# A change to a kernel

A Trainium2 kernel in raw Bass. Each change is traced through the code before it is run; then its result is given, and at the end why.

## The inputs

From the reference program:

~~~python
kernel_name = 'mk_adaln_attn_ffn_d1_seqx_r4_40bc87'
~~~

The reference program's inputs, by name, type and shape:

~~~text
x: float32 [64, 64, 1024]
cond_128: float32 [64, 128]
fside_S_0: float32 [64]
L0_cond_W0: float32 [128, 128]
L0_cond_b0: float32 [128]
L0_cond_W1: float32 [128, 128]
L0_cond_b1: float32 [128]
L0_cond_W2: float32 [128, 8]
L0_cond_b2: float32 [8]
L0_cond_weight: float32 [8, 64, 64, 1]
L0_cond_bias_k: float32 [8, 64]
L0_attn_Wq: float32 [1024, 32, 32]
L0_attn_bq: float32 [32, 32]
L0_attn_Wk: float32 [1024, 32, 1]
L0_attn_bk: float32 [32, 1]
L0_attn_Wv: float32 [1024, 32, 1]
L0_attn_bv: float32 [32, 1]
L0_cond2_weight: float32 [64, 16, 9]
L0_cond2_c_weight: float32 [64, 128]
L0_ffn_packed_weight: uint8 [512, 1024]
L0_ffn_scale: float32 []
L0_ffn_zero_point: float32 []
L0_ffn_bias: float32 [1024]
~~~

## The kernel

This version passes the check below. Parts that the changes do not touch are left out, as marked.

~~~python
import concourse.bass as bass
from concourse import mybir
from contextlib import ExitStack
F32 = mybir.dt.float32
F32R = mybir.dt.float32r
I32 = mybir.dt.int32
U8 = mybir.dt.uint8
U16 = mybir.dt.uint16
ALU = mybir.AluOpType
ACT = mybir.ActivationFunctionType
AX = mybir.AxisListType
P = 128
B, S, D = 64, 64, 1024
DH, NH = 32, 32
KE = 8
R = D // P
G, CG = 4, 16
TAPS, PAD = 9, 4
UB = 4
TU = 2
UT = UB * S
TN = UB // TU
NU = B // UB
NT = NU * TU
SLOTS = 16
SLICES = P // KE
W3 = 3 * DH
MW = P + 1
HALF = D // 2
ZLIM = 1000.0
NXT = 2
NXN = 3
NZ = 7
NP = NU + 1
AT = {}
NCOLS = 0
for _name, _n in (("cond", B), ("w0", P), ("w1", P), ("w2", KE), ("b0", 1), ("b1", 1), ("cbias", G), ("scale", 1), ("zero", 1), ("own", 4), ("b2", KE), ("mixb", P), ("brow", W3)):
    AT[_name] = slice(NCOLS, NCOLS + _n)
    NCOLS += _n
def block_program(nc, xt_in, xc_in, cols, mix_w, wq, wvk, conv_w, ctx_w, packed_t, xn_in, bias_in, out):
    ctx = ExitStack()
    with ctx:
        def sb(name, shape, dt=F32):
            return ctx.enter_context(nc.sbuf_tensor(name, shape, dt))
        def ps(name):
            return ctx.enter_context(nc.psum_tensor(name, [P, 512], F32))
        def sem(name):
            return ctx.enter_context(nc.semaphore(name))
# ... lines 49 to 54 left out
        c_lo = sb("c_lo", [P, UB, G, MW], F32R)
        w3 = sb("w3", [P, R, W3])
        z_own = sb("z_own", [P, 3, TU, W3])
        qkv_bias = sb("qkv_bias", [P, TU, W3])
        prob = sb("prob", [P, TU, DH, DH])
        k_sb = sb("k_sb", [P, TU, DH])
        k_max = sb("k_max", [P, TU])
        k_min = sb("k_min", [P, TU])
        top2 = sb("top2", [P, TU, DH])
        den = sb("den", [P, TU, DH])
        rden = sb("rden", [P, TU, DH])
        o_sb = sb("o_sb", [P, 2, TU, DH])
        o_first = sb("o_first", [P, TU, P + 2])
        u_sb = sb("u_sb", [P, 2, UB * P])
        u_hi = sb("u_hi", [P, 2, R, UT], F32R)
        u_lo = sb("u_lo", [P, 2, R, UT], F32R)
        w_ffn = sb("w_ffn", [P, R, D], F32R)
        cw = sb("cw", [P, 2, G, P])
        cw_hi = sb("cw_hi", [P, 2, G, P], F32R)
        cw_lo = sb("cw_lo", [P, 2, G, P], F32R)
        mix_t = sb("mix_t", [P, NT, 2, S])
        packed = sb("packed", [P, R, HALF], U8)
        low4 = sb("low4", [P, R, HALF], U8)
        rest_hi = sb("rest_hi", [P, P], F32R)
        rest_lo = sb("rest_lo", [P, P], F32R)
        ident = sb("ident", [P, P])
        ones = sb("ones", [P, P])
        cols_sb = sb("cols_sb", [P, NCOLS])
        cond_sb, w0_sb, w1_sb, w2_sb, b0_sb, b1_sb, cbias_sb, sc, zero, own, b2_all, mixb_all, brow_all = (
            cols_sb[:, at] for at in AT.values())
        b2_sb = b2_all[0:B, :]
        mixb_sb = mixb_all[0:KE, :]
        brow_sb = brow_all[0:NH, :]
        att = sb("att", [B, 2, KE])
        att_s = sb("att_s", [B, 3])
        mix_bias = sb("mix_bias", [P, NT])
        u_bias = sb("u_bias", [P, G, B])
        cbs = sb("cbs", [P, G])
        zp = sb("zp", [P, 5])
        zi = sb("zi", [P, 1], I32)
        flag = sb("flag", [1, 2], I32)
        bias3 = sb("bias3", [P, W3])
        early = u_sb[:, :, :].rearrange("p i t -> p (i t)")
        ctx_sb = early[:, 0:G * P].rearrange("p (g o) -> p g o", g=G)
        att_r = early[0:B, G * P:G * P + P].rearrange("b (q k) -> b q k", k=KE)
        h_sb = early[:, 5 * P:6 * P].rearrange("p (n b) -> p n b", n=2)
        att_t = early[:, 6 * P:8 * P].rearrange("p (s b) -> p s b", s=4)
        wq_home = [xt[:, 1, :, :].rearrange("p r t -> p (r t)")] + [xn[:, c, :, :].rearrange("p t l -> p (t l)") for c in range(3)]
        sel = o_c[:, :, :, :, :].rearrange("p i n g d -> p (i n g d)").rearrange("p (q r c) -> p q r c", r=R, c=CG)
        z_late = low4[:, :, :].rearrange("p r q -> p (r q)").bitcast(F32)[:, 0:4 * TU * W3].rearrange("p (a t w) -> p a t w", a=4, t=TU)
        wvk_home = prob[:, 1, 0:16, :].rearrange("p (r q) e -> p r (q e)", r=R)
        mixw = prob[:, 0, 0:8, :].rearrange("p d e -> p (d e)").rearrange("p (q i) -> p q i", i=S)
        p_f = [ps("p_f0"), ps("p_f1")]
        p_conv = [ps("p_conv0"), ps("p_conv1")]
        p_ut = [ps("p_ut0"), ps("p_ut1")]
        p_sm = [ps("p_sm0"), ps("p_sm1")]
        p_mixed = p_ut + p_f
        def qkv(a):
            return p_sm[a % 2][:, 0:TU * W3].rearrange("p (t w) -> p t w", t=TU)
        def z_ps(a):
            if a in (2, 3):
                return p_f[1][:, 0:TU * W3]
            if a in (5, 6):
                return p_sm[1][:, TU * W3:2 * TU * W3]
            return p_sm[a % 2 if a < NZ else (Z_AT[a] + 3) % 2][:, TU * W3:2 * TU * W3]
        def z_sb(a):
            return z_own[:, a % NZ, :, :] if a % NZ < 3 else z_late[:, a % NZ - 3, :, :]
        def top(a):
            return p_sm[a % 2][:, TU * W3:TU * W3 + TU * DH].rearrange("p (t d) -> p t d", t=TU)
        def num(a):
            return p_sm[a % 2][:, TU * W3 + TU * DH:TU * W3 + 2 * TU * DH].rearrange("p (t d) -> p t d", t=TU)
        def o_val(k):
            if k < TU:
                return o_first[:, k, 1:P + 1].rearrange("p (d j) -> p d j", j=4)[:, :, 0]
            return o_sb[:, (k // TU) % 2, k % TU, :]
        def copies(p, g):
            return ((p_f[0], p_ut[0], p_ut[1], p_f[0]), (p_f[0], p_sm[0]) * 2)[p][g][:, 0:TN * MW].rearrange("p (n m) -> p n m", n=TN)
        def col3(a):
            return p_sm[a % 2][:, 4 * W3:5 * W3]
        o_dram = nc.dram_tensor("o_dram", [NU, UT, DH], F32).ap()
        s_small = sem("s_small")
        s_mw = sem("s_mw")
        s_wq = [sem(f"s_wq{i}") for i in range(6)]
        s_wvk = sem("s_wvk")
        s_w3vk = sem("s_w3vk")
        s_cw = sem("s_cw")
        s_ctx = sem("s_ctx")
        s_pk = sem("s_pk")
        s_x = [sem(f"s_xt{i}") for i in range(NXT)]
        s_xn = [sem(f"s_xn{i}") for i in range(NXN)]
        s_bias = sem("s_bias")
        s_xc = [sem(f"s_xcl{i}") for i in range(2)]
        s_out = [sem(f"s_out{i}") for i in range(NXN)]
        s_ow = sem("s_ow")
        s_oc = [sem(f"s_oc{i}") for i in range(2)]
        s_ident = sem("s_ident")
        s_ones = sem("s_ones")
        s_oz = sem("s_oz")
        s_sel = sem("s_sel")
        s_rep = sem("s_rep")
        s_cwh = sem("s_cwh")
        s_cwl = sem("s_cwl")
        s_pe0 = sem("s_pe0")
        s_act0 = sem("s_act0")
        s_att = sem("s_att")
        s_mixb = sem("s_mixb")
        s_b3 = sem("s_b3")
        s_mixed = sem("s_mixed")
        s_mixt = sem("s_mixt")
        s_mixz = sem("s_mixz")
        s_w3 = sem("s_w3")
        s_col = sem("s_col")
        s_colc = sem("s_colc")
        s_zp = sem("s_zp")
        s_cbs = sem("s_cbs")
        s_flag = sem("s_flag")
        s_rest = sem("s_rest")
        s_nib = sem("s_nib")
        s_wf = sem("s_wf")
        s_wfp = sem("s_wfp")
        s_cb = sem("s_cb")
        s_ub = sem("s_ub")
        s_z = sem("s_z")
        s_zc = sem("s_zc")
        s_mix = sem("s_mix")
        s_qb = sem("s_qb")
        s_qkv = sem("s_qkv")
        s_top = sem("s_top")
        s_score = sem("s_score")
        s_sub = sem("s_sub")
        s_exp = sem("s_exp")
        s_den = sem("s_den")
        s_pv = sem("s_pv")
        s_num = sem("s_num")
        s_rden = sem("s_rden")
        s_o = sem("s_o")
        s_xo = sem("s_xo")
        s_xb = sem("s_xb")
        s_add = sem("s_add")
        s_edge = sem("s_edge")
        s_ch = sem("s_ch")
        s_cl = sem("s_cl")
        s_cl1 = sem("s_cl1")
        s_conv = sem("s_conv")
        s_u = sem("s_u")
        s_ut = sem("s_ut")
        s_uh = sem("s_uh")
        s_ul = sem("s_ul")
        s_f = sem("s_f")
        s_res = sem("s_res")
        block = ctx.enter_context(nc.Block())
        Z_AT = {7: 1, 8: 2, 9: 3, 10: 4, 11: 6, 12: 7, 13: 9, 14: 10, 15: 11}
        def unit_at(d):
            return [v for v in Z_AT if Z_AT[v] == d][0]
        def z_before(a):
            return max([a + 1] + [NZ] * (a >= 3) + [v + 1 for v in Z_AT if Z_AT[v] <= a - 3])
        def unit_of(p):
            return max(p - 1, 0)
        def batches(p):
            return range(TN * p, TN * p + TN) if p < TU else range(UB)
        def added(p, g):
            return G * p + g + 1 if p <= TU else 3 * G + 3 * (G * (p - 3) + g + 1)
        def lowered(p, g):
            return G * p + g + 1 if p < TU else G * p + g - 1
        def rows_of(v, p, g):
            n = batches(p)
            return v[:, n[0]:n[-1] + 1, g, :]
        def columns(v, p):
            return v[:, 0:len(batches(p)) * P]
        def ut_view(v, p, g):
            n = batches(p)
            return v[:, unit_of(p) % 2, :, n[0] * S:n[-1] * S + S].rearrange("p r (n g c) -> p g n r c", n=len(n), g=G)[:, g, :, :, :]
        def weights(nibble, half):
            return w_ffn[:, :, 512 * half:512 * half + 512].rearrange("p r (q e) -> p r q e", e=2)[:, :, :, nibble]
        @block.sync
        def _(eng):
            def load_x(u):
                if u >= NXT:
                    eng.wait_ge(s_z, u - NXT + 1)
                eng.dma_start(xt[:, u % NXT, :, :], xt_in[u]).then_inc(s_x[u % NXT], 16)
            def load_n(u):
                if u >= NXN:
                    eng.wait_ge(s_out[u % NXN], 32 * (u // NXN))
                eng.dma_start(xn[:, u % NXN, :, :], xn_in[u].rearrange("t p l -> p t l")).then_inc(s_xn[u % NXN], 16)
            def load_c(u):
                if u >= 2:
                    eng.wait_ge(s_cl, lowered(u - 1, G - 1))
                eng.dma_start(xc[:, u % 2, :, :, :], xc_in[u]).then_inc(s_xc[u % 2], 16)
            def store(k):
                u, t = k // TU, k % TU
                eng.wait_ge(s_res, 2 * k + 2)
                eng.dma_start(out[u, t], xn[:, u % NXN, t, :]).then_inc(s_out[u % NXN], 16)
            def save_o(a, t):
                eng.wait_ge(s_o, TU * a + t + 1)
                eng.dma_start(o_dram[a, t * P:(t + 1) * P, :], o_sb[:, a % 2, t, :]).then_inc(s_ow, 16)
            def spread_o(a):
                eng.wait_ge(s_ow, 32 * a)
                eng.wait_ge(s_add, added(max(a - 1, 1), G - 1))
                for r in range(R if a > 1 else R // 2):
                    eng.dma_start(o_c[r * CG:(r + 1) * CG, a % 2, :, :, :].rearrange("c n g d -> c (n g) d"),
                                  o_dram[a].rearrange("(k c) d -> c k d", c=CG)).then_inc(s_oc[a % 2], 16)
            def load_bias():
                eng.dma_start(bias_n[:, :], bias_in).then_inc(s_bias, 16)
            def load_packed():
                eng.dma_start(packed[:, :, :], packed_t).then_inc(s_pk, 16)
            def load_conv_weights():
                eng.dma_start(cw[:, :, :, :], conv_w).then_inc(s_cw, 16)
            def load_context():
                eng.dma_start(ctx_sb[:, :, :], ctx_w).then_inc(s_ctx, 16)
            def load_wq(n, r, c, at):
                eng.dma_start(wq_home[c][:, at:at + len(r) * D], wq[:, r[0]:r[-1] + 1, :]).then_inc(s_wq[n], 16)
            eng.dma_start(cols_sb[:, :], cols).then_inc(s_small, 16)
# ... lines 267 to 318 left out
            for i in range(5, NU + 2):
                d = i - 2
                if i < NU:
                    save_o(i, 0)
                    save_o(i, 1)
                if i - 3 in Z_AT.values() and unit_at(i - 3) + 2 < NU:
                    load_x(unit_at(i - 3) + 2)
                if i < NU:
# ... lines 327 to 338 left out
            for n in range(NXN):
                eng.wait_ge(s_out[n], 32 * len(range(n, NU, NXN)) + (16 if n == (NU - 1) % NXN else 0))
        @block.gpsimd
        def _(eng):
# ... lines 343 to 349 left out
            def add_o(p, g):
# ... lines 351 to 354 left out
                if g == 0:
                    eng.wait_ge(s_xc[b % 2], 16 * (b // 2 + 1))
                    eng.wait_ge(s_oc[b % 2], 16 * R * ((b + 1) // 2))
                else:
                    eng.wait_ge(s_add, added(p, g - 1))
                eng.tensor_tensor(x4[:, :, :, 0:3], x4[:, :, :, 0:3], o.unsqueeze(3).broadcast_to([P, UB, DH, 3]), ALU.add).then_inc(s_add, 1)
                if p == TU:
                    return
                eng.tensor_tensor(x4[0:64, :, :, 3], x4[0:64, :, :, 3], o[0:64], ALU.add).then_inc(s_add, 1)
                eng.wait_ge(s_add, added(p, g) - 2)
                eng.tensor_tensor(x0[64:P, :, :, 0], x0[64:P, :, :, 0], o[64:P], ALU.add).then_inc(s_add, 1)
            def c_low(p, g):
                if p >= TU:
                    eng.wait_ge(s_add, added(p, min(g + 1, G - 1)))
                eng.wait_ge(s_ch, G * p + g + 1)
                if p >= TU:
                    eng.wait_ge(s_conv, G * (p - 1) + g + 1)
                eng.tensor_tensor(rows_of(c_lo, p, g), rows_of(xc[:, unit_of(p) % 2, :, :, :], p, g),
                                  rows_of(c_hi, p, g).bitcast(F32), ALU.subtract).then_inc(s_cl, 1)
            def x_bias(k):
                u = k // TU
                if k % TU == 0 and u:
                    eng.wait_ge(s_add, added(u + 1, G - 1))
                eng.wait_ge(s_xn[u % NXN], 16 * (u // NXN + 1))
                if k == 0:
                    eng.wait_ge(s_bias, 16)
                x = xn[:, u % NXN, k % TU, :]
                eng.tensor_tensor(x, x, bias_n[:, :], ALU.add).then_inc(s_xb, 1)
            def x_o(k):
                u, t = k // TU, k % TU
                eng.wait_ge(s_xb, k + 1)
                eng.wait_ge(s_o, k + 1)
                runs = xn[:, u % NXN, t, :].rearrange("p (d e) -> p d e", d=DH)
                eng.tensor_tensor(runs, runs, o_val(k).unsqueeze(2).broadcast_to([P, DH, D // DH]), ALU.add).then_inc(s_xo, 1)
            def quarter_of_weights():
                eng.wait_ge(s_nib, 1)
                eng.wait_ge(s_zp, 5)
                eng.tensor_scalar(weights(0, 1), low4[:, :, 256:512], zp[:, 4:5], None, ALU.add).then_inc(s_wfp, 1)
            def split_conv_weights():
                eng.wait_ge(s_cw, 16)
                eng.tensor_copy(cw_hi[:, :, :, :], cw[:, :, :, :]).then_inc(s_cwh, 1)
                eng.wait_ge(s_cwh, 1)
                eng.tensor_tensor(cw_lo[:, :, :, :], cw[:, :, :, :], cw_hi[:, :, :, :].bitcast(F32), ALU.subtract).then_inc(s_cwl, 1)
# ... lines 398 to 459 left out
        def _(eng):
            eng.dma_start(mixw, mix_w).then_inc(s_mw, 16)
            for n, bias in enumerate((b0_sb, b1_sb)):
                eng.wait_ge(s_pe0, n + 1)
                eng.activation(h_sb[:, n, :], p_sm[0][:, 64 * n:64 * n + 64], ACT.Gelu, bias=bias).then_inc(s_act0, 1)
            eng.wait_ge(s_att, 2)
            eng.activation(att[:, 1, :], att[:, 0, :], ACT.Exp, scale=-1.0, bias=att_s[:, 0:1], accum_out=att_s[:, 1:2]).then_inc(s_act0, 1)
            eng.wait_ge(s_wvk, 16)
            eng.activation(w3[:, :, DH:W3], wvk_home, ACT.Copy).then_inc(s_w3vk, 1)
            for j in range(4):
                eng.wait_ge(s_mixed, j + 1)
# ... lines 471 to 476 left out
            def convert_weights(half, part):
                eng.wait_ge(s_nib, half + 1)
                eng.wait_ge(s_zp, 5)
                eng.activation(weights(half, part), (low4, packed)[half][:, :, 256 * part:256 * part + 256], ACT.Identity, bias=zp[:, 4:5]).then_inc(s_wf, 1)
            def z_copy(a):
                eng.wait_ge(s_z, a + 1)
                if a >= NZ:
                    eng.wait_ge(s_mix, a - NZ + 1)
                if a == 0:
                    for t in range(TU):
                        ins = eng.activation(z_sb(0)[:, t, :], p_conv[t][:, 0:W3], ACT.Copy)
                    ins.then_inc(s_zc, 1)
                else:
                    eng.activation(z_sb(a).rearrange("p t w -> p (t w)"), z_ps(a), ACT.Copy).then_inc(s_zc, 1)
            def exp(a, t):
                eng.wait_ge(s_sub, TU * a + t + 1)
                flat = prob[:, t, :, :].rearrange("p d e -> p (d e)")
                eng.activation(flat, flat, ACT.Exp, scale=float(DH) ** -0.5).then_inc(s_exp, 1)
            def c_high(p, g):
                eng.wait_ge(s_add, added(p, g))
                if p == TU and g == 0:
                    eng.wait_ge(s_edge, 2)
                if p >= TU:
                    eng.wait_ge(s_conv, G * (p - 1) + g + 1)
                eng.activation(rows_of(c_hi, p, g), rows_of(xc[:, unit_of(p) % 2, :, :, :], p, g), ACT.Copy).then_inc(s_ch, 1)
            def u_copy(p, g):
                eng.wait_ge(s_conv, G * p + g + 1)
                if G * p + g >= 2:
                    eng.wait_ge(s_ut, G * p + g - 1)
                else:
                    eng.wait_ge(s_ub, G)
                for i, n in enumerate(batches(p)):
                    bat = UB * unit_of(p) + n
                    ins = eng.activation(u_sb[:, g % 2, i * P:(i + 1) * P], p_conv[g % 2][:, i * P:(i + 1) * P], ACT.Identity,
                                         bias=u_bias[:, g, bat:bat + 1], scale=sc)
                ins.then_inc(s_u, 1)
            def u_high(p, g):
                eng.wait_ge(s_ut, G * p + g + 1)
                b = unit_of(p)
                if b >= 2:
                    eng.wait_ge(s_f, 4 * (b - 1))
                eng.activation(ut_view(u_hi, p, g), columns(p_ut[g % 2], p).rearrange("p (n r c) -> p n r c", n=len(batches(p)), r=R), ACT.Copy).then_inc(s_uh, 1)
            def bias_of_u():
                eng.wait_ge(s_cb, 1)
                eng.wait_ge(s_cbs, 1)
                for g in range(G):
                    eng.activation(u_bias[:, g, :], p_ut[0][:, B * g:B * g + B], ACT.Identity, bias=cbs[:, g:g + 1], scale=sc).then_inc(s_ub, 1)
            def load_x6():
                eng.wait_ge(s_z, 5)
                eng.dma_start(xt[:, 0, :, :], xt_in[6]).then_inc(s_x[0], 16)
            def spread_half():
                eng.wait_ge(s_ow, 32)
                eng.wait_ge(s_add, TU * G)
                for r in range(R // 2, R):
                    eng.dma_start(o_c[r * CG:(r + 1) * CG, 1, :, :, :].rearrange("c n g d -> c (n g) d"),
                                  o_dram[1].rearrange("(k c) d -> c k d", c=CG)).then_inc(s_oc[1], 16)
            eng.wait_ge(s_ident, 2)
            eng.activation(sel[:, :, :, :], ident[:, :].rearrange("p (q c) -> p q c", c=CG).unsqueeze(2).broadcast_to([P, TN * G, R, CG]), ACT.Copy).then_inc(s_sel, 1)
            z_copy(0)
            convert_weights(0, 0)
            exp(0, 0)
            exp(0, 1)
            bias_of_u()
            z_copy(1)
            convert_weights(1, 0)
            c_high(0, 0)
            convert_weights(1, 1)
            c_high(0, 1)
            c_high(0, 2)
            u_copy(0, 0)
            u_high(0, 0)
            u_copy(0, 1)
            c_high(0, 3)
            z_copy(2)
            u_high(0, 1)
            c_high(1, 0)
            exp(1, 0)
            u_copy(0, 2)
            exp(1, 1)
            u_copy(0, 3)
            u_high(0, 2)
            c_high(1, 1)
            z_copy(3)
            c_high(1, 2)
            u_copy(1, 0)
            u_high(0, 3)
            z_copy(4)
            c_high(1, 3)
            u_copy(1, 1)
            spread_half()
            load_x6()
            u_high(1, 0)
            u_copy(1, 2)
            exp(2, 0)
            c_high(2, 0)
            z_copy(5)
            c_high(2, 1)
            u_high(1, 1)
            exp(2, 1)
            c_high(2, 2)
            u_copy(1, 3)
            u_copy(2, 0)
            c_high(2, 3)
            u_high(1, 2)
            z_copy(6)
            u_high(1, 3)
            u_copy(2, 1)
            u_copy(2, 2)
            u_high(2, 0)
            u_high(2, 1)
            u_copy(2, 3)
            u_high(2, 2)
            u_high(2, 3)
            z_copy(7)
            exp(3, 0)
            c_high(3, 0)
            exp(3, 1)
            c_high(3, 1)
            c_high(3, 2)
            u_copy(3, 0)
            u_copy(3, 1)
            u_copy(3, 2)
            c_high(3, 3)
            u_high(3, 0)
            u_high(3, 1)
            u_copy(3, 3)
            u_high(3, 2)
            u_high(3, 3)
            c_high(4, 0)
            exp(4, 0)
            z_copy(8)
            c_high(4, 1)
            c_high(4, 2)
            exp(4, 1)
            u_copy(4, 0)
            c_high(4, 3)
            u_copy(4, 1)
            u_high(4, 0)
            u_copy(4, 2)
            u_high(4, 1)
            u_copy(4, 3)
            u_high(4, 2)
            exp(5, 0)
            u_high(4, 3)
            for p in range(5, NP):
                a = unit_of(p) + 1
                c_high(p, 0)
                if a < NU:
                    exp(a, 1)
                c_high(p, 1)
                c_high(p, 2)
                if p - 2 in Z_AT.values():
                    z_copy(unit_at(p - 2))
                c_high(p, 3)
                u_copy(p, 0)
                u_copy(p, 1)
                u_high(p, 0)
                u_high(p, 1)
                u_copy(p, 2)
                u_copy(p, 3)
                u_high(p, 2)
# ... lines 638 to 641 left out
        def _(eng):
            eng.wait_ge(s_small, 16)
            eng.wait_ge(s_pe0, 3)
            eng.scalar_tensor_tensor(out=att[:, 0, :], in0=p_sm[0][0:B, 128:128 + KE], scalar=-1.0, in1=b2_sb, op0=ALU.mult, op1=ALU.subtract).then_inc(s_att, 1)
            eng.wait_ge(s_att, 1)
            eng.tensor_reduce(att_s[:, 0:1], att[:, 0, :], AX.X, ALU.min).then_inc(s_att, 1)
# ... lines 648 to 651 left out
            eng.wait_ge(s_pe0, 4)
            eng.tensor_tensor(att_t[:, :, :], p_sm[0][:, 192:192 + B].unsqueeze(1).broadcast_to([P, 4, B]),
                              own.unsqueeze(2).broadcast_to([P, 4, B]), ALU.mult).then_inc(s_att, 1)
            def sum_heads(n, r, c, at):
                eng.wait_ge(s_wq[n], 16)
                eng.tensor_reduce(w3[:, r[0]:r[-1] + 1, 0:DH],
                                  wq_home[c][:, at:at + len(r) * D].rearrange("p (t d h) -> p t d h", t=len(r), h=NH),
                                  AX.X, ALU.add).then_inc(s_w3, len(r))
            sum_heads(0, (0, 1), 0, 0)
            eng.wait_ge(s_pe0, 5)
            eng.tensor_copy(bias3[:, :], p_sm[1][:, 0:W3]).then_inc(s_b3, 1)
            eng.wait_ge(s_pe0, 6)
            for h in range(2):
                eng.tensor_copy(mix_bias[h * S:h * S + S, :], p_sm[0][h * S:h * S + S, 256 + h:256 + B:2]).then_inc(s_mixb, 1)
            sum_heads(1, (2, 3), 1, 0)
            eng.tensor_scalar(zp[:, 1:2], zero, ZLIM, -ZLIM, ALU.min, ALU.max).then_inc(s_zp, 1)
            eng.tensor_scalar(cbs[:, :], cbias_sb, sc, None, ALU.mult).then_inc(s_cbs, 1)
            eng.wait_ge(s_zp, 1)
# ... lines 670 to 685 left out
            def down(v):
                return v.unsqueeze(2).broadcast_to([P, DH, DH])
            def along(v):
                return v.unsqueeze(1).broadcast_to([P, DH, DH])
            def bias_of_qkv(a):
                if a == 0:
                    eng.wait_ge(s_col, 1)
                for t in range(TU):
                    eng.scalar_tensor_tensor(out=qkv_bias[:, t, :], in0=col3(a if a else 1), scalar=mix_bias[:, TU * a + t:TU * a + t + 1],
                                             in1=bias3[:, :], op0=ALU.mult, op1=ALU.add).then_inc(s_qb, 1)
                if a == 0:
                    eng.tensor_copy(col3(0), col3(1)).then_inc(s_colc, 1)
            def softmax_top(a):
# ... lines 699 to 701 left out
                eng.wait_ge(s_qb, TU * (a + 1))
                eng.tensor_tensor(k_sb[:, :, :], qkv(a)[:, :, 2 * DH:W3], qkv_bias[:, :, 2 * DH:W3], ALU.add).then_inc(s_qkv, 1)
                eng.tensor_tensor(qkv(a)[:, :, 0:2 * DH], qkv(a)[:, :, 0:2 * DH], qkv_bias[:, :, 0:2 * DH], ALU.add).then_inc(s_qkv, 1)
                q, k = qkv(a)[:, :, 0:DH], k_sb[:, :, :]
                eng.wait_ge(s_qkv, 2 * a + 1)
                for dst, op in ((k_max, ALU.max), (k_min, ALU.min)):
                    eng.tensor_reduce(dst[:, :], k, AX.X, op).then_inc(s_top, 1)
                eng.wait_ge(s_qkv, 2 * a + 2)
# ... lines 710 to 712 left out
                eng.wait_ge(s_top, 5 * a + 4)
                eng.tensor_tensor(top(a), top(a), top2[:, :, :], ALU.max).then_inc(s_top, 1)
            def score(a, t):
                eng.tensor_tensor(prob[:, t, :, :], down(qkv(a)[:, t, 0:DH]), along(k_sb[:, t, :]), ALU.mult).then_inc(s_score, 1)
            def subtract(a, t):
                eng.wait_ge(s_score, TU * a + t + 1)
                eng.wait_ge(s_top, 5 * a + 5)
                eng.tensor_tensor(prob[:, t, :, :], prob[:, t, :, :], down(top(a)[:, t, :]), ALU.subtract).then_inc(s_sub, 1)
            def sum_exp(a, t):
                eng.wait_ge(s_exp, TU * a + t + 1)
                eng.tensor_reduce(den[:, t, :], prob[:, t, :, :], AX.X, ALU.add).then_inc(s_den, 1)
            def times_v(a, t):
                eng.wait_ge(s_den, TU * a + t + 1)
                eng.tensor_tensor(prob[:, t, :, :], prob[:, t, :, :], along(qkv(a)[:, t, DH:2 * DH]), ALU.mult).then_inc(s_pv, 1)
            def sum_v(a, t):
                eng.wait_ge(s_pv, TU * a + t + 1)
                eng.tensor_reduce(num(a)[:, t, :], prob[:, t, :, :], AX.X, ALU.add).then_inc(s_num, 1)
            def divide(a, t):
# ... lines 731 to 734 left out
                if a == 0:
                    eng.wait_ge(s_oz, 1)
                    eng.tensor_tensor(o_first[:, t, 1:P + 1].rearrange("p (d j) -> p d j", j=4), num(0)[:, t, :].unsqueeze(2).broadcast_to([P, DH, 4]),
                                      rden[:, t, :].unsqueeze(2).broadcast_to([P, DH, 4]), ALU.mult).then_inc(s_o, 1)
                    return
                if a >= 3:
                    eng.wait_ge(s_xo, TU * (a - 1))
                    eng.wait_ge(s_ow, 32 * (a - 2))
                eng.tensor_tensor(o_val(k), num(a)[:, t, :], rden[:, t, :], ALU.mult).then_inc(s_o, 1)
            def add_first(p, g):
                if p == 0 and g == 0:
                    eng.wait_ge(s_xc[0], 16)
                eng.wait_ge(s_rep, G * p + g + 1)
                x = rows_of(xc[:, 0, :, :, :], p, g)
                eng.tensor_tensor(x, copies(p, g), x, ALU.add).then_inc(s_add, 1)
            def add_edges():
                eng.wait_ge(s_xc[1], 16)
                eng.wait_ge(s_oc[1], 16 * R)
                for rows, at in ((slice(0, 64), 1), (slice(64, P), 0)):
                    x = xc[rows, 1, :, :, at:at + P].rearrange("p n g (d j) -> p n g d j", j=4)[:, :, :, :, 3 * at]
                    eng.tensor_tensor(x, x, o_c[rows, 1, :, :, :], ALU.add).then_inc(s_edge, 1)
            def c_low(p, g):
                eng.wait_ge(s_ch, G * p + g + 1)
                eng.wait_ge(s_conv, G * (p - 1) + g + 1)
                eng.tensor_tensor(rows_of(c_lo, p, g), rows_of(xc[:, unit_of(p) % 2, :, :, :], p, g),
                                  rows_of(c_hi, p, g).bitcast(F32), ALU.subtract).then_inc(s_cl1, 1)
            def turn_u(p, g):
                eng.wait_ge(s_u, G * p + g + 1)
                if G * p + g >= 2:
                    eng.wait_ge(s_ul, G * p + g - 1)
                else:
                    eng.wait_ge(s_add, g + 2)
                eng.transpose(columns(p_ut[g % 2], p), columns(u_sb[:, g % 2, :], p)).then_inc(s_ut, 1)
            def u_low(p, g):
                eng.wait_ge(s_uh, G * p + g + 1)
                eng.tensor_tensor(ut_view(u_lo, p, g), columns(p_ut[g % 2], p).rearrange("p (n r c) -> p n r c", n=len(batches(p)), r=R),
                                  ut_view(u_hi, p, g).bitcast(F32), ALU.subtract).then_inc(s_ul, 1)
            def finish(k, half):
                eng.wait_ge(s_f, 2 * k + half + 1)
                if half == 0:
                    eng.wait_ge(s_xo, k + 1)
                    eng.wait_ge(s_xb, k + 1)
                x = xn[:, (k // TU) % NXN, k % TU, 512 * half:512 * half + 512]
                eng.tensor_tensor(x, p_f[half][:, :], x, ALU.add).then_inc(s_res, 1)
            def attend(a, t):
                sum_exp(a, t)
                times_v(a, t)
                sum_v(a, t)
                divide(a, t)
            def scores(a):
                softmax_top(a)
                for t in range(TU):
                    score(a, t)
                    subtract(a, t)
            pairs, low = packed[:, :, :].bitcast(U16), low4[:, :, :].bitcast(U16)
            def low_nibbles():
                eng.wait_ge(s_pk, 16)
                eng.tensor_scalar(low, pairs, 0x0F0F, None, ALU.bitwise_and).then_inc(s_nib, 1)
            def high_nibbles():
                eng.wait_ge(s_nib, 1)
                eng.tensor_scalar(pairs, pairs, 4, 0x0F0F, ALU.logical_shift_right, ALU.bitwise_and).then_inc(s_nib, 1)
# ... lines 796 to 922 left out
            subtract(5, 0)
            turn_u(4, 2)
            finish(5, 0)
            turn_u(4, 3)
            u_low(4, 2)
            u_low(4, 3)
            for i in range(5, NU + 2):
                a, b, d = i, i - 1, i - 2
                if a < NU:
                    score(a, 1)
                    subtract(a, 1)
                finish(TU * d - 1, 1)
                if a < NU:
                    sum_exp(a, 0)
                    sum_exp(a, 1)
                    times_v(a, 0)
                    times_v(a, 1)
                    sum_v(a, 0)
                finish(TU * d, 0)
                if a < NU:
                    divide(a, 0)
                    sum_v(a, 1)
                    divide(a, 1)
                if a + 1 < NU:
                    softmax_top(a + 1)
                if b < NU:
                    turn_u(b + 1, 0)
                    turn_u(b + 1, 1)
                finish(TU * d, 1)
                if b < NU:
                    u_low(b + 1, 0)
                    u_low(b + 1, 1)
                if a + 1 < NU:
                    score(a + 1, 0)
                if b < NU:
                    turn_u(b + 1, 2)
                if a + 1 < NU:
                    subtract(a + 1, 0)
                if b < NU:
                    turn_u(b + 1, 3)
                    u_low(b + 1, 2)
                finish(TU * d + 1, 0)
                if b < NU:
                    u_low(b + 1, 3)
            finish(NT - 1, 1)
        @block.tensor
        def _(eng):
            mm = eng.matmul
            def keep_busy(bank, n):
                for _ in range(n):
                    mm(bank[:, 0:P], ones[:, :], ones[:, :], start=True, stop=True)
            def project(a, t, half=None):
                if t == 0 and not half:
                    eng.wait_ge(s_x[a % NXT], 16 * (a // NXT + 1))
                    if a == 1:
                        eng.wait_ge(s_colc, 1)
                    if a in (3, 6):
                        eng.wait_ge(s_zc, a)
                    if a == 4:
                        eng.wait_ge(s_add, TU * G)
                    if a in (4, 5):
                        eng.wait_ge(s_o, TU * (a - 3))
                    if a >= NZ:
                        eng.wait_ge(s_o, TU * (Z_AT[a] + 2))
                for r in range(R) if half is None else range(4 * half, 4 * half + 4):
                    last = mm(z_ps(a)[:, t * W3:(t + 1) * W3], xt[:, a % NXT, r, t * P:(t + 1) * P], w3[:, r, :], start=(r == 0), stop=(r == R - 1))
                if t == TU - 1 and half != 0:
                    last.then_inc(s_z, 1)
            def mix(a):
                eng.wait_ge(s_zc, a + 1 if a < 2 else 5 if a == 2 else z_before(a))
                if a >= 2:
                    eng.wait_ge(s_o, TU * (a - 1))
                for t in range(TU):
                    last = mm(qkv(a)[:, t, :], mix_t[:, TU * a + t, :, :].rearrange("p h s -> p (h s)"), z_sb(a)[:, t, :], start=True, stop=True)
                last.then_inc(s_mix, 1)
            def conv(p, g):
                if p == 0 and g == 0:
                    eng.wait_ge(s_cwl, 1)
                if G * p + g >= 2:
                    eng.wait_ge(s_u, G * p + g - 1)
                if p == TU and g < 2:
                    eng.wait_ge(s_cl1, g + 1)
                else:
                    eng.wait_ge(s_cl, lowered(p, g))
                n = 0
                for shift in range(2):
                    for w, src in ((cw_hi, c_hi), (cw_hi, c_lo), (cw_lo, c_hi)):
                        last = mm(columns(p_conv[g % 2], p), w[:, shift, g, :], rows_of(src, p, g)[:, :, shift:shift + P], start=(n == 0), stop=(n == 5))
                        n += 1
                last.then_inc(s_conv, 1)
            def product(k, half, r, u, **flags):
                t = k % TU
                return mm(p_f[half][:, :], u[:, (k // TU) % 2, r, t * P:(t + 1) * P], w_ffn[:, r, 512 * half:512 * half + 512], **flags)
            def open_bank(k, half):
                if k:
                    eng.wait_ge(s_res, 2 * k + half - 1)
                elif half == 0:
                    eng.wait_ge(s_add, TU * G - 1)
                else:
                    eng.wait_ge(s_zc, 4)
                product(k, half, 0, u_hi, start=True, stop=False)
            def linear(k, slot):
                half, n = slot // 4, slot % 4
                if slot == 0:
                    if k == 0:
                        eng.wait_ge(s_wf, 2)
                        eng.wait_ge(s_rest, 2)
                    eng.wait_ge(s_ul, G * (k + 1 if k < TU else k // TU + 2))
                    open_bank(k, 0)
                for r in (2 * n, 2 * n + 1):
                    if r:
                        product(k, half, r, u_hi, start=False, stop=False)
                    if r < R - 1:
                        product(k, half, r, u_lo, start=False, stop=False)
                    else:
                        if half == 0:
                            if k == 0:
                                eng.wait_ge(s_wf, 3)
                                eng.wait_ge(s_wfp, 1)
                            open_bank(k, 1)
                            with eng.If(inexact != 0):
                                for q in range(R):
                                    for u in (u_hi, u_lo):
                                        for w in (rest_hi, rest_lo):
                                            for h in range(2):
                                                mm(p_f[h][:, :], u[:, (k // TU) % 2, q, (k % TU) * P:(k % TU) * P + P],
                                                   w[:, :].unsqueeze(1).broadcast_to([P, 4, P]), start=False, stop=False)
                        product(k, half, r, u_lo, start=False, stop=True).then_inc(s_f, 1)
            def context():
                eng.wait_ge(s_ctx, 16)
                for g in range(G):
                    last = mm(p_ut[0][:, B * g:B * g + B], ctx_sb[:, g, :], cond_sb, start=True, stop=True)
                last.then_inc(s_cb, 1)
            def copy_o(p, g):
                if g == 0:
                    eng.wait_ge(s_o, p + 1)
                    if p == 0:
                        eng.wait_ge(s_sel, 1)
                        eng.wait_ge(s_ub, G)
                if p or g == 3:
                    eng.wait_ge(s_add, 1 if p == 0 else max(G, G + g - 1))
                for n in range(TN):
                    for h in range(2):
                        last = mm(copies(p, g)[h * S:h * S + S, n, :], sel[:, n * G + g, 4 * h:4 * h + 4, :].rearrange("p r c -> p (r c)"),
                                  o_first[:, p, h:h + MW], start=True, stop=True)
                last.then_inc(s_rep, 1)
            eng.wait_ge(s_small, 16)
            mm(p_sm[0][:, 0:B], w0_sb, cond_sb, start=True, stop=True).then_inc(s_pe0, 1)
            eng.wait_ge(s_act0, 1)
            mm(p_sm[0][:, B:2 * B], w1_sb, h_sb[:, 0, :], start=True, stop=True).then_inc(s_pe0, 1)
            eng.wait_ge(s_act0, 2)
            mm(p_sm[0][0:B, 128:128 + KE], h_sb[:, 1, :], w2_sb, start=True, stop=True).then_inc(s_pe0, 1)
            eng.wait_ge(s_att, 4)
            eng.wait_ge(s_ident, 2)
            eng.transpose(p_sm[0][:, 192:192 + B], att_r[:, :, :].rearrange("b q k -> b (q k)"), ident[0:B, 0:B]).then_inc(s_pe0, 1)
            eng.wait_ge(s_ones, 1)
            mm(p_sm[1][:, 0:W3], ones[0:NH, :], brow_sb, start=True, stop=True).then_inc(s_pe0, 1)
            eng.wait_ge(s_att, 5)
            eng.wait_ge(s_mw, 16)
            for n in range(4):
                for j in range(4):
                    rows = slice(32 * j, 32 * j + 32)
                    for h in range(2):
                        last = mm(p_mixed[j][h * S:h * S + S, P * n:P * n + P].rearrange("p (s t) -> p s t", s=4), mixw[rows, n, :], att_t[rows, :, h::2],
                                  start=True, stop=True)
                    if n == 3:
                        last.then_inc(s_mixed, 1)
            mm(p_sm[0][:, 256:256 + B], mixb_sb, att_t[0:KE, 0, :], start=True, stop=True).then_inc(s_pe0, 1)
            keep_busy(p_conv[0], 7)
            eng.wait_ge(s_x[0], 16)
            eng.wait_ge(s_w3vk, 1)
            eng.wait_ge(s_b3, 1)
            eng.wait_ge(s_mixb, 2)
            for r in range(R):
                eng.wait_ge(s_w3, r + 1)
                last = mm(col3(1), ones[:, :], w3[:, r, :], start=(r == 0), stop=(r == R - 1))
                if r == R - 1:
                    last.then_inc(s_col, 1)
                for t in range(TU):
                    last = mm(p_conv[t][:, 0:W3], xt[:, 0, r, t * P:(t + 1) * P], w3[:, r, :], start=(r == 0), stop=(r == R - 1))
            last.then_inc(s_z, 1)
            eng.wait_ge(s_colc, 1)
            eng.wait_ge(s_mixt, 8)
            mix(0)
            project(2, 0, 0)
            project(1, 0, 0)
            project(2, 0, 1)
            project(1, 0, 1)
            context()
            project(2, 1, 0)
            project(1, 1, 0)
            project(1, 1, 1)
            eng.wait_ge(s_flag, 1)
            inexact = eng.value_load(flag[0:1, 0:1], min_val=0, max_val=1)
            copy_o(0, 0)
            mix(1)
            copy_o(0, 1)
            project(2, 1, 1)
            copy_o(0, 2)
            conv(0, 0)
            copy_o(0, 3)
            conv(0, 1)
            copy_o(1, 0)
            copy_o(1, 1)
            conv(0, 2)
            conv(0, 3)
            project(3, 0, 0)
            copy_o(1, 2)
            project(3, 0, 1)
            conv(1, 0)
            copy_o(1, 3)
            project(3, 1, 0)
            project(4, 0, 0)
            project(3, 1, 1)
            conv(1, 1)
            project(4, 0, 1)
            project(4, 1, 0)
            project(4, 1, 1)
            conv(1, 2)
            mix(2)
            project(5, 0, 0)
            project(5, 0, 1)
            project(5, 1, 0)
            linear(0, 0)
            linear(0, 1)
            project(5, 1, 1)
            linear(0, 2)
            linear(0, 3)
            linear(0, 4)
            linear(0, 5)
            project(6, 0, 0)
            project(6, 0, 1)
            conv(1, 3)
            conv(2, 0)
            project(6, 1, 0)
            linear(0, 6)
            project(6, 1, 1)
            linear(0, 7)
            conv(2, 1)
            conv(2, 2)
            linear(1, 0)
            mix(3)
            conv(2, 3)
            linear(1, 1)
            linear(1, 2)
            project(7, 0)
            linear(1, 3)
            linear(1, 4)
            linear(1, 5)
            linear(1, 6)
            project(7, 1)
            linear(1, 7)
            mix(4)
            linear(2, 0)
            linear(2, 1)
            linear(2, 2)
            conv(3, 0)
            linear(2, 3)
            linear(2, 4)
            linear(2, 5)
            linear(2, 6)
            linear(2, 7)
            conv(3, 1)
            conv(3, 2)
            project(8, 0)
            project(8, 1)
            linear(3, 0)
            conv(3, 3)
            linear(3, 1)
            linear(3, 2)
            linear(3, 3)
            linear(3, 4)
            linear(3, 5)
            linear(3, 6)
            linear(3, 7)
            conv(4, 0)
            linear(4, 0)
            linear(4, 1)
            linear(4, 2)
            linear(4, 3)
            linear(4, 4)
            linear(4, 5)
            conv(4, 1)
            linear(4, 6)
            mix(5)
            linear(4, 7)
            conv(4, 2)
            linear(5, 0)
            linear(5, 1)
            conv(4, 3)
            linear(5, 2)
            linear(5, 3)
            linear(5, 4)
# ... lines 1216 to 1218 left out
            for d in range(3, NU):
                if d in Z_AT.values():
                    project(unit_at(d), 0)
                    project(unit_at(d), 1)
# ... lines 1223 to 1247 left out
def kernel(**inputs):
# ... lines 1249 to 1251 left out
    def arr(name):
        return np.asarray(inputs[name])
# ... lines 1254 to 1265 left out
    mixb[0:KE] = np.tile(arr("L0_cond_bias_k"), (1, 2))
    brow = np.zeros((P, W3), np.float32)
    brow[0:NH, 0:DH] = arr("L0_attn_bq").T
    brow[0, DH:2 * DH] = arr("L0_attn_bv").reshape(DH)
# ... lines 1270 to 1272 left out
    def rows(v):
        return np.broadcast_to(v.reshape(1, -1), (P, v.size))
    small = {"cond": arr("cond_128").T, "w0": arr("L0_cond_W0"), "w1": arr("L0_cond_W1"), "w2": arr("L0_cond_W2"),
             "b0": arr("L0_cond_b0").reshape(P, 1), "b1": arr("L0_cond_b1").reshape(P, 1),
             "cbias": np.tile(arr("fside_S_0").reshape(G, CG).T, (R, 1)),
# ... lines 1278 to 1294 left out
    for name, a in arrays.items():
        arrays[name] = a = np.ascontiguousarray(a)
        args[name] = nc.dram_tensor(name + "_in", a.shape, mybir.dt.from_np(a.dtype), kind="ExternalInput").ap()
    args["out"] = nc.dram_tensor("out_0", (NU, TU, P, D), F32, kind="ExternalOutput").ap()
# ... lines 1299 to 1302 left out
~~~

## The check

Each version is built for the chip and then run in the instruction-level simulator with its race detector on. The run must end, and the outputs must be finite and agree with the reference within bounds. A version can fail by a data race, a semaphore race, a deadlock, NaN or inf, wrong values, a read of memory that it has not written, or a refusal by the build. The simulator fills memory that was never written with NaN and refuses most reads of bytes that still belong to an earlier tile. The race detector takes semaphore waits and drains, with what follows from them, as order. Queue order serves between TensorE's matmuls and transposes, except in the row-tile case below; on another engine it does not order a compute instruction's write after an earlier compute instruction's read, whatever the distance. It also counts as data races, when nothing orders them, two engines on one PSUM bank and 32-partition quadrant, reads included; two matmuls from different row tiles of one tiling mode into one bank and quadrant; and two Pool instructions in which different Q7 cores both read or both write the same 16 partitions, the cores being counted from each operand's start partition. A wait on an engine's compute instruction covers its earlier compute instructions. Most reads of SBUF or PSUM bytes last written under another tensor's name are refused, padding included.

## Change 1, to the kernel above

~~~diff
--- before.py
+++ after.py
@@ -112,11 +112,9 @@
         def qkv(a):
             return p_sm[a % 2][:, 0:TU * W3].rearrange("p (t w) -> p t w", t=TU)
         def z_ps(a):
-            if a in (2, 3):
+            if 2 <= a < NZ:
                 return p_f[1][:, 0:TU * W3]
-            if a in (5, 6):
-                return p_sm[1][:, TU * W3:2 * TU * W3]
-            return p_sm[a % 2 if a < NZ else (Z_AT[a] + 3) % 2][:, TU * W3:2 * TU * W3]
+            return p_sm[1 if a < NZ else (Z_AT[a] + 3) % 2][:, TU * W3:2 * TU * W3]
         def z_sb(a):
             return z_own[:, a % NZ, :, :] if a % NZ < 3 else z_late[:, a % NZ - 3, :, :]
         def top(a):
@@ -207,7 +205,7 @@
         def unit_at(d):
             return [v for v in Z_AT if Z_AT[v] == d][0]
         def z_before(a):
-            return max([a + 1] + [NZ] * (a >= 3) + [v + 1 for v in Z_AT if Z_AT[v] <= a - 3])
+            return max([a + 1] + [v + 1 for v in Z_AT if Z_AT[v] <= a - 3])
         def unit_of(p):
             return max(p - 1, 0)
         def batches(p):
@@ -561,15 +559,16 @@
             u_copy(1, 0)
             u_high(0, 3)
             z_copy(4)
+            load_x6()
+            z_copy(5)
+            z_copy(6)
             c_high(1, 3)
             u_copy(1, 1)
             spread_half()
-            load_x6()
             u_high(1, 0)
             u_copy(1, 2)
             exp(2, 0)
             c_high(2, 0)
-            z_copy(5)
             c_high(2, 1)
             u_high(1, 1)
             exp(2, 1)
@@ -578,7 +577,6 @@
             u_copy(2, 0)
             c_high(2, 3)
             u_high(1, 2)
-            z_copy(6)
             u_high(1, 3)
             u_copy(2, 1)
             u_copy(2, 2)
@@ -976,12 +974,8 @@
                     eng.wait_ge(s_x[a % NXT], 16 * (a // NXT + 1))
                     if a == 1:
                         eng.wait_ge(s_colc, 1)
-                    if a in (3, 6):
+                    if 3 <= a < NZ:
                         eng.wait_ge(s_zc, a)
-                    if a == 4:
-                        eng.wait_ge(s_add, TU * G)
-                    if a in (4, 5):
-                        eng.wait_ge(s_o, TU * (a - 3))
                     if a >= NZ:
                         eng.wait_ge(s_o, TU * (Z_AT[a] + 2))
                 for r in range(R) if half is None else range(4 * half, 4 * half + 4):
@@ -989,9 +983,11 @@
                 if t == TU - 1 and half != 0:
                     last.then_inc(s_z, 1)
             def mix(a):
-                eng.wait_ge(s_zc, a + 1 if a < 2 else 5 if a == 2 else z_before(a))
+                eng.wait_ge(s_zc, z_before(a))
                 if a >= 2:
                     eng.wait_ge(s_o, TU * (a - 1))
+                if a == 2:
+                    eng.wait_ge(s_add, TU * G)
                 for t in range(TU):
                     last = mm(qkv(a)[:, t, :], mix_t[:, TU * a + t, :, :].rearrange("p h s -> p (h s)"), z_sb(a)[:, t, :], start=True, stop=True)
                 last.then_inc(s_mix, 1)
@@ -1019,7 +1015,7 @@
                 elif half == 0:
                     eng.wait_ge(s_add, TU * G - 1)
                 else:
-                    eng.wait_ge(s_zc, 4)
+                    eng.wait_ge(s_zc, NZ)
                 product(k, half, 0, u_hi, start=True, stop=False)
             def linear(k, slot):
                 half, n = slot // 4, slot % 4
@@ -1132,8 +1128,8 @@
             conv(1, 0)
             copy_o(1, 3)
             project(3, 1, 0)
+            project(3, 1, 1)
             project(4, 0, 0)
-            project(3, 1, 1)
             conv(1, 1)
             project(4, 0, 1)
             project(4, 1, 0)
@@ -1143,20 +1139,20 @@
             project(5, 0, 0)
             project(5, 0, 1)
             project(5, 1, 0)
+            project(5, 1, 1)
+            project(6, 0, 0)
+            project(6, 0, 1)
+            project(6, 1, 0)
+            project(6, 1, 1)
             linear(0, 0)
             linear(0, 1)
-            project(5, 1, 1)
             linear(0, 2)
             linear(0, 3)
             linear(0, 4)
             linear(0, 5)
-            project(6, 0, 0)
-            project(6, 0, 1)
             conv(1, 3)
             conv(2, 0)
-            project(6, 1, 0)
             linear(0, 6)
-            project(6, 1, 1)
             linear(0, 7)
             conv(2, 1)
             conv(2, 2)
~~~

### Trace

1. The diff, hunk by hunk.
- `z_ps`: units 2 to 6 all go to `p_f[1][:, 0:192]`. Unit 4 leaves `p_sm[0]`, units 5 and 6 leave `p_sm[1]`.
- `z_before`: the `NZ` term for `a >= 3` goes.
- ACT queue: `load_x6`, `z_copy(5)` and `z_copy(6)` move directly behind `z_copy(4)`.
- `project`: units 3 to 6 wait `s_zc >= a`. The `s_add` wait of unit 4 and the `s_o` waits of units 4 and 5 go.
- `mix`: waits `z_before(a)`; `mix(2)` gains `s_add >= 8` and drops `s_zc >= 5`.
- `open_bank(0, 1)`: waits `s_zc >= 7`, before 4.
- PE queue: `project(3,1,1)` goes ahead of `project(4,0,0)`; projections 5 and 6 are finished before `linear(0,0)`.

2. Bank `p_f[1]`. Can a projection overwrite one not yet copied? `project(3)` waits `s_zc >= 3`, `project(4)` 4, `project(5)` 5 and `project(6)` 6. `z_copy(a)` increments once each, in order 0 to 6, so `project(a)` starts after `z_copy(a-1)` completes. The wait sits at `t == 0 and not half`, thus at `project(a,0,0)`. It covers both the byte reuse and PE-against-ACT on one bank.

3. Accumulation groups. The Trainium skill's PSUM page says a starting matmul clears the bits of the whole bank over its quadrants. Could unit 4's start cut unit 3's open group? The new order is (3,1,0), (3,1,1), (4,0,0), conv(1,1), (4,0,1), (4,1,0), (4,1,1). Unit 3's t=1 group closes at r=7 before unit 4 starts. The conv writes `p_conv[1]`. For unit 5, t=0 closes in (5,0,1) and t=1 in (5,1,1); unit 6 follows whole. The early interleaving of units 2 and 1 uses `p_f[1]` and `p_sm[1]`, since `z_ps(1)` still gives `p_sm[1]`.

4. `p_f[1]` afterwards. `linear(0,3)` reaches r=7 with half 0 and calls `open_bank(0,1)`, waiting `s_zc >= 7`, which is `z_copy(6)`. No projection enters that bank later: units 7 and up go to `p_sm`. The optional `If` block follows this open. The `copies` list names `p_f[0]`, `p_ut` and `p_sm[0]`, never `p_f[1]`. Closed.

5. `mix(2)` into `p_sm[0][:, 0:192]`. The last earlier users are `copies(1,1)` and `copies(1,3)`, columns 0:258, read by DVE in `add_first(1,3)`, the eighth increment of `s_add`. The new `s_add >= 8` covers it. Unit 0's qkv, top and num are covered by `s_o >= 2`. Its source is `z_sb(2)` with `s_zc >= 3`. The old 5 guarded `z_ps(4)`, which has left the bank.
Could `bias_of_qkv(2)`, which reads `col3(2)` in `p_sm[0]`, collide? Its place on DVE is left out. The old `project(4,0,0)` wrote that bank after `s_add >= 8` and `s_o >= 2`, so a read before that point stays covered by the same two waits, now in `mix(2)`. A read placed behind the wait on `mix(2)` is ordered after it. The visible lines give no third place.

6. `mix(3)` into `p_sm[1]`. `z_before(3)` gives 4, because the smallest `Z_AT` is 1. `s_o >= 4` is kept, covering unit 1's DVE work in that bank. PE has already waited `s_zc >= 7` in `linear(0,3)`, so ACT's reads are all covered. `z_before(4)` stays max(5, 8) = 8, and the values for 0 and 1 stay 1 and 2.

7. Earlier writes into `z_late`, which lies over `low4`. Each unit takes 768 bytes; `z_copy(5)` writes 1536:2304 and `z_copy(6)` 2304:3072. `low4` is read by `convert_weights(0, ...)` on ACT and `quarter_of_weights` on Pool. Is the Pool read ordered? `z_copy(3)` already writes 0:768, which includes columns 256:512 of r=0, so the same Pool instruction must precede it. The order available is `s_z >= 4`, behind `conv(1,0)` with `s_cl >= 5`, hence Pool's work up to `c_low(1,0)`.
Did moving `project(3,1,1)` ahead of the old `s_add >= 8` wait shorten that? `add_first(1,3)` waits `s_rep >= 8`, from `copy_o(1,3)`, still before `project(3,1,0)`, and `conv(1,0)` is before both. The printed DVE operations of this phase wait on no later Pool semaphore. ACT's own conversion read is covered by `conv(0,2)` waiting `s_u >= 1`, which covers earlier ACT work, and then `s_z`. `z_copy(5)` and `z_copy(6)` come still later.

8. Deadlock around unit 4. `project(4,0,0)`, ahead of `conv(1,1)`, needs `z_copy(3)`. ACT before it has `c_high(1,1)` (`s_add >= 6`), `u_high(0,2)`, `u_copy(0,3)` (`s_conv >= 4`) and `exp(1,1)`. None needs `conv(1,1)`; the first user, `u_copy(1,1)`, is later. `z_copy(3)` needs `s_z >= 4`, supplied by `project(3,1,1)`, now ahead. The old order would have stuck here; the swap removes that.

9. Deadlock around units 5 and 6. Before `z_copy(4)` ACT has `u_copy(1,0)` (conv 5, done) and `u_high(0,3)`. `conv(1,2)` needs `s_u >= 5`, which is `u_copy(1,0)`, and `s_cl >= 7`, from `c_high(1,2)`; both precede. `mix(2)` needs `s_zc` 3, `s_o` 2 and `s_add` 8. `project(5)` needs `s_zc` 5 and `s_x[1] >= 48`. `load_x6` needs `s_z >= 5`, already given, so the DMA issues before ACT blocks on `z_copy(5)`. `project(5,1,1)` gives `s_z` 6, then `z_copy(5)`, `s_zc` 6, `project(6)` with `s_x[0] >= 64`, `s_z` 7 and `z_copy(6)`. No conv or linear is needed in between, and no cycle shows.

10. The delayed ACT work. `c_high(1,3)` and `u_copy(1,1)` now stand behind `z_copy(6)`. `conv(1,3)` wants `s_u >= 6` and `s_cl >= 8`, after `linear(0,5)`. `linear(0,0)` wants `s_ul >= 4`, from `u_high(0,3)`, earlier on ACT. One dependence stays unseen: the sync queue's place for the unit-5 load. If it stood behind `load_c(2)` (`s_cl >= 8`), or behind an output save that depends on `turn_u(1,1)`, there would be a cycle. Those lines are left out; its own wait is only `s_z >= 4`, so nothing printed puts it there.

11. Slot reuse of `xt`. `load_x6` overwrites slot 0 after `s_z >= 5`, when unit 4 has been read. PE waited 48 on `s_x[0]` before that, so increments of two loads do not mix. The later `load_x` waits are untouched.

12. Weighing. The bank reuse, the groups and the visible waits close. The riskiest new access is `linear(0,3)` opening `p_f[1]` after five projections shared it, closed by `eng.wait_ge(s_zc, NZ)`. The remaining risk is a hang through unseen sync or DVE order. The forecast is that the version passes.

Verdict before the run: it passes the check (chance of passing: 84 in 100).

### Result

The version passed the check.

## Why change 1 passed

A near version failed with a data race:

~~~text
PsumBankConflict: PSUM bank conflict (core 0): PE WRITE(p_sm0) and the earlier DVE READ(p_sm0) both use PSUM bank 6, partitions 0-31, and nothing orders them: the earlier instruction is DVE instruction #76 and engine PE is only synchronized with DVE instructions through #75.
Prior Instruction I-2261 : DVE TensorTensor wait:S[s_rep]>=8 out=[dt.float32@xc_set+1419:[[4128, 128], [516, 2], [1, 129]]] in=[dt.float32@p_sm0_set:[[512, 128], [1, 258]], dt.float32@xc_set+1419:[[4128, 128], [516, 2], [1, 129]]] op=AluOpType.add  update:S[s_add]++1
[cut]
~~~

From that version to this one:

~~~diff
--- before.py
+++ after.py
@@ -987,4 +987,6 @@
                 if a >= 2:
                     eng.wait_ge(s_o, TU * (a - 1))
+                if a == 2:
+                    eng.wait_ge(s_add, TU * G)
                 for t in range(TU):
                     last = mm(qkv(a)[:, t, :], mix_t[:, TU * a + t, :, :].rearrange("p h s -> p (h s)"), z_sb(a)[:, t, :], start=True, stop=True)
~~~

The easiest break was `p_sm[0]` at `mix(2)`. `add_first(1, 3)` reads `copies(1, 3)`, columns 0:258 of that bank, and is the eighth increment of `s_add`. In the kernel before the change, `project(4, 0, 0)` ran ahead of `mix(2)`, wrote the same bank, and waited `s_add >= TU * G`, which is 8. The change moves unit 4 to `p_f[1]` and removes that wait. `mix(2)` thereby becomes the next PE writer of the bank, and `s_o >= 2` covers DVE's work only up to the end of unit 0's attention, which comes before `add_first(1, 3)`. The added `if a == 2: eng.wait_ge(s_add, TU * G)` restores the order.

The near version lacks exactly those two lines. Its message names the earlier DVE read, with wait `s_rep >= 8` and a 258-column input from `p_sm0`, which fits `add_first(1, 3)`. PE is synchronized only through DVE #75, and the read is #76. The PE instruction is cut from the message; it is likely the first matmul of `mix(2)`.

The rule is the checker's, named in the message: two engines on one PSUM bank and 32-partition quadrant need an order. The Trainium skill's PSUM page says the same of the hardware, reads included.

In `p_f[1]`, `s_zc >= a` separates each projection from the previous copy, and `s_zc >= NZ` guards the bank's first linear use.

The trace in hindsight. The forecast was right. Step 5 decided it: it names `add_first(1,3)` as the eighth `s_add` increment and the new wait in `mix(2)` as its cover. Recounting the waits of steps 2, 6, 8, 9 and 11 gives the stated values.

Some steps rested partly on left-out lines, among them step 5 on the place of `bias_of_qkv(2)`, step 7 on Pool's order around `quarter_of_weights`, and step 10 on the sync queue's place for the unit-5 load. The pass settles that no race is reported and no cycle arises there in the simulator; a chip run is not run.

To carry over. When a projection is moved to another PSUM bank and its waits are deleted, find the next PE writer of the bank it left and check that this writer still waits for the last DVE read there.
